# A change to a kernel

A Trainium2 kernel in raw Bass. Each change is traced through the code before it is run; then its result is given, and at the end why.

## The inputs

From the reference program:

~~~python
kernel_name = 'mk_hybrid_d1_jaxref_r8_8fe8f1'
~~~

The reference program's inputs, by name, type and shape:

~~~text
L0_attn_a_x: float32 [16, 256, 128]
L0_attn_a_Wq: float32 [128, 128]
L0_attn_a_Wk: float32 [128, 128]
L0_attn_a_Wv: float32 [128, 256]
L0_attn_a_Wg: float32 [128, 256]
L0_attn_a_gk_w1: float32 [128, 16]
L0_attn_a_gk_w2: float32 [16, 128]
L0_attn_a_gk_b2: float32 [128]
L0_attn_a_g_norm_w: float32 [64]
L0_attn_a_Wo: float32 [256, 128]
L0_attn_b_time_decay: float32 [128]
L0_attn_b_time_first: float32 [128]
L0_attn_b_w_tk: float32 [128, 128]
L0_attn_b_w_tv: float32 [128, 128]
L0_attn_b_w_tr: float32 [128, 128]
L0_attn_b_w_ck: float32 [128, 512]
L0_attn_b_w_cv: float32 [512, 128]
L0_attn_b_w_cr: float32 [128, 128]
L0_attn_b_ln1_g: float32 [128]
L0_attn_b_ln1_b: float32 [128]
L0_attn_b_ln2_g: float32 [128]
L0_attn_b_ln2_b: float32 [128]
L0_attn_b_mix_k: float32 [1, 1, 128]
L0_attn_b_mix_v: float32 [1, 1, 128]
L0_attn_b_mix_r: float32 [1, 1, 128]
L0_attn_b_cmix_k: float32 [1, 1, 128]
L0_attn_b_cmix_r: float32 [1, 1, 128]
L0_ffn_Wqkv: float32 [384, 128]
L0_ffn_bqkv: float32 [384]
L0_ffn_Wo: float32 [128, 128]
L0_ffn_bo: float32 [128]
L0_ffn_g1: float32 [128]
L0_ffn_be1: float32 [128]
L0_ffn_g2: float32 [128]
L0_ffn_be2: float32 [128]
L0_ffn_Wg: float32 [8, 128]
L0_ffn_W1: float32 [8, 128, 512]
L0_ffn_b1: float32 [8, 512]
L0_ffn_W2: float32 [8, 512, 128]
L0_ffn_b2: float32 [8, 128]
~~~

## The kernel

This version passes the check below. Parts that the changes do not touch are left out, as marked.

~~~python
from contextlib import ExitStack
import numpy as np
import concourse.bass as bass
import concourse.mybir as mybir
F32, I32, BF16 = mybir.dt.float32, mybir.dt.int32, mybir.dt.bfloat16
ALU, ACT, AX = mybir.AluOpType, mybir.ActivationFunctionType, mybir.AxisListType
P, D, SEQ, L = 128, 128, 16, 256
EPS = 1e-5
EXP_LN = "natural_log_exp_and_others"
SIG_CLAMP = 40.0
class PhaseSemaphores:
    def __init__(self, nc, ctx, tag):
        self.nc, self.tag, self.sems = nc, tag, []
        ctx.callback(self.clear)
    def __call__(self, name):
        self.sems.append(self.nc.alloc_semaphore(name=self.tag + name))
# ... lines 17 to 20 left out
def wait_apart(eng, apart, sem, value):
    eng.wait_ge(sem, value)
    if apart is not None and not isinstance(value, int):
        eng.sem_inc(apart, 1)
class Chain:
    def __init__(self, eng, sem, apart=None):
        self.eng, self.sem, self.apart, self.base, self.n = eng, sem, apart, 0, 0
    def enter(self, base):
        self.base, self.n = base, 0
    def mark(self, ins):
        self.n += 1
        ins.then_inc(self.sem, 1)
        return self.n
    def need(self, n, apart=None):
        wait_apart(self.eng, apart or self.apart, self.sem, self.base + n)
    def link(self, ins, apart=None):
        self.need(self.mark(ins), apart)
    def leave(self, steps):
        assert self.n == steps, (self.n, steps)
# ... lines 40 to 49 left out
def stats_to_mean_var(nc, dve, sem, st, mv, var_eps, base=0):
# ... lines 51 to 60 left out
EXPERTS, DF = 8, 512
REGION = SEQ * L + P
RESULTS = SEQ * L + 2 * EXPERTS * P
BLOCKS = SEQ * L // P + EXPERTS
ROW = 2 * D + 1
ROWS = EXPERTS * REGION + EXPERTS * P
def const_array():
# ... lines 68 to 74 left out
    row = lambda v: np.broadcast_to(np.asarray(v)[None, :], (P, len(v)))
# ... lines 76 to 95 left out
    C = {k: t[:, a:a + n] for k, (a, n) in CONST_COLS.items()}
# ... lines 97 to 100 left out
def gla_phase(nc, io, C, x_dram, x1_dram, load_later_weights):
    UNITS, CH = 16, 2
    GATE, SCALE, CLAMP = 1.0 / 16.0, 32.0 ** -0.5, 16.0 * 80.0
    WEIGHTS = 9
    with ExitStack() as ctx:
        sb = lambda name, shape: ctx.enter_context(nc.sbuf_tensor("gla_" + name, shape, F32))
        sem = PhaseSemaphores(nc, ctx, "gla_")
        each = lambda name, shape: [sb(f"{name}{j}", shape) for j in range(2)]
        x = sb("x", [P, UNITS * CH, D])
        wqk, wvg, w1t, w2, w12 = sb("wqk", [P, 256]), sb("wvg", [P, 512]), sb("w1t", [16, P]), sb("w2", [16, P]), sb("w12", [P, P])
        wo, won, wn, b2 = sb("wo", [P, 2, D]), sb("won", [P, 2, D]), sb("wn", [P, 1]), sb("b2", [P, 1])
        st, mv, ve, rs = each("st", [P, CH, 6]), each("mv", [P, CH, 2]), each("ve", [P, CH]), each("rs", [P, CH])
# ... lines 113 to 117 left out
        ktok, S, am = each("ktok", [P, P]), each("S", [P, 256]), each("am", [P, CH, 4, P])
# ... lines 119 to 121 left out
        ps = ctx.enter_context(nc.psum_tensor("gla_ps", [P, 8, 512], F32))
# ... lines 123 to 128 left out
        oT_ps, out_ps = ps[:, 7, :], ps[:, 7, 0:256]
# ... lines 130 to 133 left out
        s_mv, s_rs, s_h, s_hTp, s_hT, s_z, s_zl, s_dec, s_e = (sem(k) for k in (
# ... lines 135 to 140 left out
        s_sq, s_ss, s_rr, s_og, s_on, s_oTp, s_oT, s_out, s_x1, s_st = (sem(k) for k in (
            "o_squared", "o_sums", "o_rstd", "o_gated", "o_normed", "oT_psum", "oT_copied", "out_product", "x1_ready",
            "x1_stored"))
        c_dve_s, c_dve_a, c_act_a, c_act_b, c_pool_s, c_pool_c, apart = (sem(k) for k in (
            "dve_steps_statistics", "dve_steps_projections", "act_steps_projections", "act_steps_attention",
            "pool_steps_statistics", "pool_steps_output", "apart"))
        def bodies(eng, body):
            for n in range(-3, 3):
                body(n, n % 2, [n + k >= 0 for k in range(-1, 4)])
            with eng.Fori(0, (UNITS - 6) // 2) as i:
                for k in range(2):
                    body(2 * i + k + 3, (k + 1) % 2, [True] * 5)
            for n in range(UNITS - 3, UNITS + 1):
                body(n, n % 2, [n + k < UNITS for k in range(-1, 4)])
# ... lines 155 to 159 left out
        def _(sp):
            def load(n, j):
                sp.dma_start(x[:, bass.ds(n * CH, CH), :], x_dram[bass.ds(n, 1)].rearrange("s (c p) d -> p (s c) d", p=P)
                             ).then_inc(s_x[j], 16)
# ... lines 164 to 175 left out
        def _(pe):
            def body(n, j, has):
# ... lines 178 to 181 left out
                    nc.tensor.transpose(kt_ps, kt[bj][:, 0:P], C["ident"]).then_inc(s_ktp, 1)
# ... lines 183 to 185 left out
                        last = nc.tensor.transpose(hT_ps[:, P * ch:P * ch + P], h[j][:, ch, :], C["ident"])
# ... lines 187 to 248 left out
        def _(act):
            in_a, in_b = Chain(act, c_act_a), Chain(act, c_act_b)
            def body(n, j, has):
# ... lines 252 to 302 left out
        def _(pool):
            in_s, in_c = Chain(pool, c_pool_s, apart), Chain(pool, c_pool_c, apart)
            def body(n, j, has):
                d, c, b, a, s = n - 1, n, n + 1, n + 2, n + 3
                dj, bj, sj, has_d, has_c, has_b, has_a, has_s = 1 - j, 1 - j, 1 - j, *has
                in_s.enter(s)
                in_c.enter(c)
                if has_s:
                    wait_apart(pool, apart, s_mv, s + 1)
                    in_s.link(nc.gpsimd.tensor_scalar(ve[sj][:, :], mv[sj][:, :, 1], EPS, None, ALU.add))
                    nc.gpsimd.tensor_tensor(rs[sj][:, :], ve[sj][:, :], C["neg_half"][:, 0:CH], ALU.pow).then_inc(s_rs, 1)
                if has_c:
                    wait_apart(pool, apart, s_ss, c + 1)
                    in_c.link(nc.gpsimd.tensor_scalar(sv[j][:, :], ss[j][:, :], 1.0 / 64, EPS, ALU.mult, ALU.add))
                    nc.gpsimd.tensor_tensor(rr[j][:, :], sv[j][:, :], C["neg_half"][:, 0:8], ALU.pow).then_inc(s_rr, 1)
                    pool.wait_ge(s_rr, c + 1)
                    wait_apart(pool, apart, s_og, c + 1)
                    nc.gpsimd.tensor_tensor(on[j][:, :, :].rearrange("p c (g e) -> p (c g) e", e=64),
                                            og[j][:, :, :].rearrange("p c (g e) -> p (c g) e", e=64),
                                            rr[j][:, :].unsqueeze(2).to_broadcast([P, 8, 64]), ALU.mult).then_inc(s_on, 1)
                if has_b:
                    pool.wait_ge(s_gs, b + 1)
                    nc.gpsimd.tensor_tensor(gg[bj][:, :, :], gc[bj][:, :, :], gs[bj][:, :, :], ALU.mult).then_inc(s_gg, 1)
# ... lines 326 to 331 left out
        def _(dve):
            in_s, in_a = Chain(dve, c_dve_s), Chain(dve, c_dve_a)
            V = nc.vector
            def body(n, j, has):
# ... lines 336 to 397 left out
def ffn_attention(nc, io, C, F, x_dram, tag):
# ... lines 399 to 402 left out
    with ExitStack() as ctx:
        sb = lambda name, shape, dt=F32: ctx.enter_context(nc.sbuf_tensor(tag + name, shape, dt))
        sem = PhaseSemaphores(nc, ctx, tag)
        each = lambda name, shape, dt=F32: [sb(f"{name}{j}", shape, dt) for j in range(2)]
# ... lines 407 to 417 left out
        r, st, mv, ve, rst = (each("r", [P, CT, D]), each("st", [P, CT, 6]), each("mv", [P, CT, 2]), each("ve", [P, CT]),
                              each("rst", [P, CT]))
        rg, row, yT = each("rg", [P, CT, D]), each("row", [P, CT, ROW]), each("yT", [P, 256])
# ... lines 421 to 425 left out
        ps = ctx.enter_context(nc.psum_tensor(tag + "ps", [P, 8, 512], F32))
        hT_ps, q_ps, k_ps, v_ps = ps[:, 0, 0:256], ps[:, 1, 0:256], ps[:, 2, 0:256], ps[:, 2, 256:512]
        s_ps, pt_ps, pv_ps, mha_ps = ps[:, 3, 0:256], ps[:, 4, 0:256], ps[:, 5, 0:256], ps[:, 5, 256:512]
        yT_ps, lg_ps, rank_ps = ps[:, 6, 0:256], ps[:, 7, 0:16], ps[:, 7, 32:56]
        s_ends, s_pads, s_x = sem("expert_ends_ready"), sem("pads_stored"), sem("x_ready")
        s_xl = [sem(f"x_loaded{j}") for j in range(2)]
        s_smv, s_srs, s_h, s_hb, s_hTp, s_hT, s_q, s_kv, s_qx, s_kvc = (sem(k) for k in (
# ... lines 433 to 436 left out
        s_mha, s_r, s_st, s_rst, s_y, s_xc, s_yTp, s_yT = (sem(k) for k in (
# ... lines 438 to 440 left out
        c_s, c_b, c_c, c_d, c_pool_s, c_pool_c, apart = (sem(k) for k in (
            "dve_steps_s", "dve_steps_b", "dve_steps_c", "dve_steps_d", "pool_steps_s", "pool_steps_c", "apart"))
        tiles = lambda a: a.rearrange("p (c e) -> p c e", c=CT)
        def bodies(eng, body):
            for n in range(-3, 3):
                body(n, n % 2, [n + k >= 0 for k in range(-1, 4)])
            with eng.Fori(0, (UNITS - 6) // 2) as i:
                for k in range(2):
                    body(2 * i + k + 3, (k + 1) % 2, [True] * 5)
            for n in range(UNITS - 3, UNITS + 1):
                body(n, n % 2, [n + k < UNITS for k in range(-1, 4)])
# ... lines 452 to 454 left out
        def store_pads(eng, experts):
            eng.wait_ge(s_ends, 1)
            for e in experts:
                start = eng.value_load(F["tables"][0:1, 2 * BLOCKS + e:2 * BLOCKS + e + 1], min_val=0, max_val=ROWS - P)
                eng.dma_start(F["scratch_rows"][bass.ds(start, P), :], pads[:, e, :]).then_inc(s_pads, 16)
        block = ctx.enter_context(nc.Block())
        @block.sync
        def _(sp):
            by_tile = x_dram.rearrange("s (g l) d -> g l s d", l=8)
            def load(n, j):
                for t in range(CT):
                    sp.dma_start(x[:, bass.ds(n * CT + t, 1), :], by_tile[bass.ds(n * CT + t, 1)]).then_inc(s_xl[j], 16)
            def loaded(count, j):
                sp.wait_ge(s_xl[j], count)
                sp.sem_inc(s_x, 1)
# ... lines 470 to 478 left out
            sp.wait_ge(s_pads, 16 * EXPERTS)
        @block.tensor
        def _(pe):
            def body(n, j, has):
# ... lines 483 to 485 left out
                if has_d:
                    pe.wait_ge(s_yT, d + 1)
# ... lines 488 to 493 left out
                if has_a:
                    pe.wait_ge(s_h, a + 1)
                    for t in range(CT):
                        last = nc.tensor.transpose(hT_ps[:, P * t:P * t + P], h[aj][:, t, :], C["ident"])
# ... lines 498 to 514 left out
                        last = nc.tensor.transpose(pt_ps[:, P * t:P * t + P], pr[bj][:, 4 * t:4 * t + 4, :], C["ident"])
# ... lines 516 to 526 left out
                if has_b:
                    pe.wait_ge(s_px, b + 1)
                    if has_c:
                        pe.wait_ge(s_r, c + 1)
# ... lines 531 to 542 left out
                    nc.tensor.matmul(s_ps, C["ident"], mask[:, :, :], start=True, stop=False, skip_group_check=True)
# ... lines 544 to 548 left out
                if has_c:
                    pe.wait_ge(s_y, c + 1)
                    for t in range(CT):
                        last = nc.tensor.transpose(yT_ps[:, P * t:P * t + P], row[cj][:, t, 0:D], C["ident"])
                    last.then_inc(s_yTp, 1)
            bodies(pe, body)
        @block.scalar
        def _(act):
            def body(n, j, has):
                c, b, a = n, n + 1, n + 2
                cj, bj, aj = j, 1 - j, j
                has_d, has_c, has_b, has_a, has_s = has
                if has_a:
                    act.wait_ge(s_hTp, a + 1)
                    nc.scalar.activation(hT[aj][:, :], hT_ps, ACT.Copy).then_inc(s_hT, 1)
                if has_b:
                    act.wait_ge(s_sd, b + 1)
                    nc.scalar.activation(ex[bj][:, :, :], sd[bj][:, :, :], ACT.Exp, scale=SCALE).then_inc(s_ex, 1)
                if has_a:
                    act.wait_ge(s_q, a + 1)
                    for hd in range(4):
                        rows = slice(32 * hd, 32 * hd + 32)
                        last = nc.scalar.activation(qx[aj][rows, :, hd, :], q_ps[rows, :].rearrange("p (l s) -> p l s", s=16),
                                                    ACT.Identity, bias=bq[rows])
                    last.then_inc(s_qx, 1)
                if has_b:
                    act.wait_ge(s_pt, b + 1)
                    for k in range(4):
                        last = nc.scalar.activation(*pT_quarter(bj, k), ACT.Copy)
                    last.then_inc(s_px, 1)
                if has_a:
                    act.wait_ge(s_kv, a + 1)
                    nc.scalar.activation(kT[aj][:, :], k_ps, ACT.Identity, bias=bk)
                    nc.scalar.activation(v[aj][:, :, :], tiles(v_ps), ACT.Copy).then_inc(s_kvc, 1)
                if has_b:
                    act.wait_ge(s_pv, b + 1)
                    nc.scalar.activation(oT[bj][:, :, :], tiles(pv_ps), ACT.Identity, bias=bv).then_inc(s_oT, 1)
                if has_c:
                    act.wait_ge(s_yTp, c + 1)
                    nc.scalar.activation(yT[cj][:, :], yT_ps, ACT.Copy).then_inc(s_yT, 1)
                    nc.scalar.activation(row[cj][:, :, D:2 * D], x[:, bass.ds(c * CT, CT), :], ACT.Copy).then_inc(s_xc, 1)
# ... lines 590 to 593 left out
        def _(pool):
# ... lines 595 to 597 left out
            def body(n, j, has):
                d, c, b, s = n - 1, n, n + 1, n + 3
                dj, cj, bj, sj = 1 - j, j, 1 - j, 1 - j
                has_d, has_c, has_b, has_a, has_s = has
                in_s.enter(s)
                in_c.enter(c)
                if has_b:
                    pool.wait_ge(s_h, b + 1)
                    G_.tensor_tensor(hb[bj][:, :, :], h[bj][:, :, :], wide(bo), ALU.add).then_inc(s_hb, 1)
                if has_c:
                    wait_apart(pool, apart, s_st, c + 1)
                    in_c.link(G_.tensor_scalar(ve[cj][:, :], mv[cj][:, :, 1], EPS, None, ALU.add))
                    G_.tensor_tensor(rst[cj][:, :], ve[cj][:, :], C["neg_half"][:, 0:CT], ALU.pow).then_inc(s_rst, 1)
                if has_s:
                    wait_apart(pool, apart, s_smv, s + 1)
                    in_s.link(G_.tensor_scalar(sve[sj][:, :], smv[sj][:, :, 1], EPS, None, ALU.add))
                    G_.tensor_tensor(srs[sj][:, :], sve[sj][:, :], C["neg_half"][:, 0:CT], ALU.pow).then_inc(s_srs, 1)
                if has_d:
                    wait_apart(pool, apart, s_xc, d + 1)
                    wait_apart(pool, apart, s_dest, d + 1)
                    for t in range(CT):
                        G_.indirect_dma_start(F["scratch_rows"], bass.IndirectOffsetOnAxis(ap=dest[dj][:, t:t + 1], axis=0),
                                              row[dj][:, t, :], None).then_inc(s_scat[dj], 16)
# ... lines 621 to 624 left out
        def _(dve):
            in_s, in_b, in_c, in_d = (Chain(dve, k) for k in (c_s, c_b, c_c, c_d))
            V = nc.vector
            def body(n, j, has):
# ... lines 629 to 635 left out
                if has_b:
# ... lines 637 to 639 left out
                    V.tensor_tensor(sd[bj][:, :, :], scores, mx[bj][:, :].unsqueeze(2).to_broadcast([P, 8, 32]),
                                    ALU.subtract).then_inc(s_sd, 1)
# ... lines 642 to 658 left out
                if has_c:
                    dve.wait_ge(s_mha, c + 1)
                    dve.wait_ge(s_hb, c + 1)
                    V.tensor_tensor(r[cj][:, :, :], tiles(mha_ps), hb[cj][:, :, :], ALU.add).then_inc(s_r, 1)
                    dve.wait_ge(s_r, c + 1)
# ... lines 664 to 668 left out
                    last.then_inc(s_st, 1)
# ... lines 670 to 677 left out
                if has_c:
                    dve.wait_ge(s_st, c + 1)
# ... lines 680 to 682 left out
                if has_d:
                    dve.wait_ge(s_rank, d + 1)
                    in_d.link(V.tensor_tensor(rk[dj][:, :, :], tiles(rank_ps[:, 0:16]),
                                              base[dj][:, :].unsqueeze(1).to_broadcast([P, CT, EXPERTS]), ALU.add))
# ... lines 687 to 692 left out
                if has_c:
                    if not isinstance(n, int) or n >= 2:
                        dve.wait_ge(s_scat[cj], (n - cj) * 8 * CT)
                    V.tensor_copy(row[cj][:, :, 2 * D:ROW], C["token"][:, bass.ds(c * CT, CT)].unsqueeze(2))
                    dve.wait_ge(s_rst, c + 1)
                    in_c.need(last)
                    for t in range(CT):
                        mine = V.scalar_tensor_tensor(row[cj][:, t, 0:D], rg[cj][:, t, :], rst[cj][:, t:t + 1], be1,
                                                      ALU.mult, ALU.add)
                    mine.then_inc(s_y, 1)
                if has_s:
# ... lines 704 to 706 left out
                    for t in range(CT):
                        mine = V.tensor_scalar(h[sj][:, t, :], x[:, s * CT + t, :], smv[sj][:, t, 0:1], srs[sj][:, t:t + 1],
                                               ALU.subtract, ALU.mult)
                    mine.then_inc(s_h, 1)
            V.tensor_copy(base[0][:, :], C["region_start"])
            bodies(dve, body)
            routing_tables(nc, dve, C, F, base[0], sb, sem, s_ends)
def routing_tables(nc, dve, C, F, base, sb, sem, s_ends):
    s = sem("table_steps")
    count = [0]
    def link(ins):
        count[0] += 1
        ins.then_inc(s, 1)
        dve.wait_ge(s, count[0])
    n_f, n_i, nb_i, nb, cum = (sb("t_n", [P, EXPERTS]), sb("t_ni", [P, EXPERTS], I32), sb("t_nbi", [P, EXPERTS], I32),
                               sb("t_nb", [P, EXPERTS]), sb("t_cum", [P, EXPERTS]))
    skip, past, pskip = sb("t_skip", [P, EXPERTS]), sb("t_past", [P, BLOCKS, EXPERTS]), sb("t_ps", [P, BLOCKS, EXPERTS])
    expert, rows = sb("t_e", [P, BLOCKS]), sb("t_r", [P, BLOCKS])
    nc.vector.tensor_copy(F["tables"][0:1, 2 * BLOCKS:2 * BLOCKS + EXPERTS], base[0:1, :]).then_inc(s_ends, 1)
    link(nc.vector.tensor_tensor(n_f[:, :], base[:, :], C["region_start"], ALU.subtract))
    link(nc.vector.tensor_scalar(n_i[:, :], n_f[:, :], float(P - 1), None, ALU.add))
    link(nc.vector.tensor_scalar(nb_i[:, :], n_i[:, :], 7, None, ALU.logical_shift_right))
    link(nc.vector.tensor_copy(nb[:, :], nb_i[:, :]))
    link(nc.vector.tensor_tensor_scan(cum[:, :], C["ones"][:, 0:EXPERTS], nb[:, :], 0.0, ALU.mult, ALU.add))
    link(nc.vector.tensor_scalar(skip[:, :], nb[:, :], -float(P), float(REGION), ALU.mult, ALU.add))
    shape = [P, BLOCKS, EXPERTS]
    block = C["block"].unsqueeze(2).to_broadcast(shape)
    link(nc.vector.tensor_tensor(past[:, :, :], block, cum[:, :].unsqueeze(1).to_broadcast(shape), ALU.is_ge))
    link(nc.vector.tensor_tensor(pskip[:, :, :], past[:, :, :], skip[:, :].unsqueeze(1).to_broadcast(shape), ALU.mult))
    link(nc.vector.tensor_reduce(expert[:, :], past[:, :, :], AX.X, ALU.add))
    link(nc.vector.tensor_reduce(rows[:, :], pskip[:, :, :], AX.X, ALU.add))
    link(nc.vector.tensor_scalar(F["tables"][0:1, 0:BLOCKS], expert[0:1, :], float(EXPERTS - 1), None, ALU.min))
    link(nc.vector.scalar_tensor_tensor(F["tables"][0:1, BLOCKS:2 * BLOCKS], C["block"][0:1, :], float(P), rows[0:1, :],
                                        ALU.mult, ALU.add))
# ... lines 741 to 747 stand in the diff
        sb = lambda name, shape, dt=F32: ctx.enter_context(nc.sbuf_tensor(tag + name, shape, dt))
# ... lines 749 to 925 stand in the diff
    LIM = 30.0
    DVE_EVEN, DVE_ODD, DVE_A, DVE_B, DVE_C, ACT_B, ACT_D, POOL_C = 4, 2, 1, 7, 5, 4, 2, 2
    with ExitStack() as ctx:
        sb = lambda name, shape, dt=F32: ctx.enter_context(nc.sbuf_tensor("rk_" + name, shape, dt))
        sem = PhaseSemaphores(nc, ctx, "rk_")
        each = lambda names, shape: ([sb(f"{name}{j}", shape) for j in range(2)] for name in names.split())
        x = sb("x", [P, UNITS * CT, D])
        wk, wv, wr, wcr, wck, cols = (W[k] for k in ("w_tk", "w_tv", "w_tr", "w_cr", "w_ck", "rwkv_cols"))
        wcv = W["w_cv"].rearrange("p (f d) -> p f d", d=D)
        ln1g, ln1b, ln2g, ln2b, mixk, mixv, mixr, cmixk, cmixr, decay, first = (cols[:, k:k + 1] for k in range(11))
        U = sb("U", [P, 1])
        TWO = 2 * CT
        sst, smv = sb("sst", [P, TWO, 6]), sb("smv", [P, TWO, 2])
        sve, rs1, t1, t2, rs2, rs12, nm12, rs1u, nm1 = (sb(k, [P, TWO]) for k in (
            "sve", "rs1", "t1", "t2", "rs2", "rs12", "nm12", "rs1u", "nm1"))
        u, hn = each("u hn", [P, CT, D])
        hT, = each("hT", [P, L + 1])
        dh, xk, xv, xr = each("dh xk xv xr", [P, L])
        m, Q, wkv = each("m Q wkv", [P, L + 1])
        mu, muc, X, Xi, e1, e2, lnQ, lam, G, Gi, al, bv, vs = each("mu muc X Xi e1 e2 lnQ lam G Gi al bv vs", [P, L])
        lw, sw, rc, re, rl, sr = each("lw sw rc re rl sr", [P, L])
        d1, d2, yv, ry = each("d1 d2 yv ry", [P, L])
        xp, h2, xs = each("xp h2 xs", [P, CT, D])
        st, = each("st", [P, CT, 6])
        mv, = each("mv", [P, CT, 2])
        ve, rst, nm = each("ve rst rnm", [P, CT])
        h2T, = each("h2T", [P, L + 1])
        dh2, ck, cr = each("dh2 ck cr", [P, L])
        rk, kk = each("rk kk", [P, FC, L])
        cc, ce, cl, sc = each("cc ce cl sc", [P, L])
        o, = each("o", [P, CT, D])
        ps = ctx.enter_context(nc.psum_tensor("rk_ps", [P, 8, 512], F32))
        hT_ps, k_ps, r_ps, v_ps = ps[:, 0, 0:256], ps[:, 1, 0:256], ps[:, 1, 256:512], ps[:, 2, 0:256]
        w_ps, h2T_ps = ps[:, 3, 0:256], ps[:, 3, 256:512]
        kk_ps, kv_ps, cr_ps = ps[:, 4:6, :], ps[:, 6, 0:256], ps[:, 7, 0:256]
        s_U, s_set, s_store = (sem(k) for k in ("first_exp", "bounds_set", "stored"))
# ... lines 962 to 968 left out
        s_d2, s_yv, s_ry, s_wp, s_st, s_rst, s_nm, s_h2, s_h2Tp, s_h2T, s_cmix, s_xs = (sem(k) for k in (
            "d2_ready", "y_ready", "ry_ready", "w_psum", "xp_stats", "xp_rstd", "xp_norm_ready", "h2_ready", "h2T_psum",
            "h2T_copied", "cmixed", "x_plus_xp"))
        s_kk, s_relu, s_kk2, s_crp, s_kv, s_cc, s_sc, s_o, s_out = (sem(k) for k in (
# ... lines 973 to 975 left out
        c_even, c_odd, c_a, c_b, c_c, c_act_b, c_act_d, c_pool, c_pool_s, apart = (sem(k) for k in (
# ... lines 977 to 979 left out
        def pair_of(a, pair):
            return a // 2 if isinstance(a, int) else pair - 1
        def bodies(eng, body):
            def whole(n):
                a = n + 3
                pair = a // 2 + 1
                body(n, n % 2, [0 <= n + k < UNITS for k in range(-1, 4)], pair if pair < UNITS // 2 else None)
            for n in range(-3, 1):
                whole(n)
            with eng.Fori(0, (UNITS - 6) // 2) as i:
                body(2 * i + 1, 1, [True] * 5, i + 3)
                body(2 * i + 2, 0, [True] * 5, i + 3)
            for n in range(UNITS - 5, UNITS + 1):
                whole(n)
        block = ctx.enter_context(nc.Block())
        @block.sync
        def _(sp):
            def load(n, j):
                sp.dma_start(x[:, bass.ds(n * CT, CT), :], x_dram[bass.ds(n, 1)].rearrange("s (c p) d -> p (s c) d", p=P)
                             ).then_inc(s_x[j], 16)
            for j in range(2):
                load(j, j)
            with sp.Fori(0, UNITS // 2 - 1) as i:
                for j in range(2):
                    sp.wait_ge(s_x[j], 16 * i + 16)
                    load(2 * i + 2 + j, j)
            with sp.Fori(0, UNITS) as n:
                sp.wait_ge(s_out, n + 1)
                sp.dma_start(out_dram[bass.ts(n, 1)].rearrange("s (c p) d -> p (s c) d", p=P),
                             x[:, bass.ts(n, CT), :]).then_inc(s_store, 16)
            sp.wait_ge(s_store, 16 * UNITS)
        @block.tensor
        def _(pe):
            def body(n, j, has, pair):
# ... lines 1014 to 1019 left out
                        last = nc.tensor.transpose(hT_ps[:, P * t:P * t + P], hn[aj][:, t, :], C["ident"])
# ... lines 1021 to 1033 left out
                        last = nc.tensor.transpose(w_ps[:, P * t:P * t + P], ry[cj][:, P * t:P * t + P], C["ident"])
# ... lines 1035 to 1043 left out
                        last = nc.tensor.transpose(h2T_ps[:, P * t:P * t + P], h2[cj][:, t, :], C["ident"])
# ... lines 1045 to 1065 left out
        def _(act):
# ... lines 1067 to 1071 left out
            def body(n, j, has, pair):
# ... lines 1073 to 1077 left out
                if has_b:
                    act.wait_ge(s_kvr, b + 1)
                    nc.scalar.activation(vs[bj][:, :], v_ps, ACT.Copy).then_inc(s_vs, 1)
# ... lines 1081 to 1087 left out
                if has_a:
                    act.wait_ge(s_hTp, a + 1)
                    nc.scalar.activation(hT[aj][:, 1:L + 1], hT_ps, ACT.Identity, bias=ln1b, scale=ln1g).then_inc(s_hT, 1)
# ... lines 1091 to 1094 left out
                if has_d:
                    act.wait_ge(s_kk, d + 1)
                    nc.scalar.activation(rk[dj][:, :, :].rearrange("p f t -> p (f t)"), kk_ps.rearrange("p b t -> p (b t)"),
                                         ACT.Relu).then_inc(s_relu, 1)
# ... lines 1099 to 1124 left out
                if has_a:
                    if not isinstance(n, int) or n > -2:
                        wait_apart(act, apart, s_st, a - 1)
# ... lines 1128 to 1134 left out
            nc.scalar.activation(U[:, :], first, ACT.Exp).then_inc(s_U, 1)
# ... lines 1136 to 1138 left out
        def _(pool):
            in_c, in_s = Chain(pool, c_pool, apart), Chain(pool, c_pool_s, apart)
            G_ = nc.gpsimd
            def rstd1(pair):
# ... lines 1143 to 1145 left out
                G_.tensor_tensor(rs1[:, :], sve[:, :], C["neg_half"][:, 0:TWO], ALU.pow).then_inc(s_rs1, 1)
            def square(dj, f):
                part = rk[dj][:, f:f + FC // 2, :]
                G_.tensor_tensor(kk[dj][:, f:f + FC // 2, :], part, part, ALU.mult).then_inc(s_kk2, 1)
            def rstd2(pair):
                pool.wait_ge(s_var2, pair + 1)
                G_.tensor_tensor(rs2[:, :], t1[:, :], C["neg_half"][:, 0:TWO], ALU.pow).then_inc(s_rs2, 1)
            def body(n, j, has, pair):
                e, d, c, b, a = n - 1, n, n + 1, n + 2, n + 3
                ej, dj, cj = 1 - j, j, 1 - j
                has_e, has_d, has_c, has_b, has_a = has
                in_c.enter(c * POOL_C)
                if has_c:
                    pool.wait_ge(s_d2, c + 1)
                    pool.wait_ge(s_vs, c + 1)
                    in_c.link(G_.tensor_tensor(yv[cj][:, :], d2[cj][:, :], vs[cj][:, :], ALU.add))
                    wait_apart(pool, apart, s_sr, c + 1)
                    G_.tensor_tensor(ry[cj][:, :], yv[cj][:, :], sr[cj][:, :], ALU.mult).then_inc(s_ry, 1)
                if has_e:
                    pool.wait_ge(s_o, e + 1)
                    wait_apart(pool, apart, s_xs, e + 1)
                    G_.tensor_tensor(x[:, bass.ds(e * CT, CT), :], o[ej][:, :, :], xs[ej][:, :, :], ALU.add
                                     ).then_inc(s_out, 1)
                if has_d:
                    pool.wait_ge(s_relu, d + 1)
                    square(dj, 0)
                if has_c:
                    wait_apart(pool, apart, s_st, c + 1)
                    in_c.link(G_.tensor_scalar(ve[cj][:, :], mv[cj][:, :, 1], EPS, None, ALU.add))
                    G_.tensor_tensor(rst[cj][:, :], ve[cj][:, :], C["neg_half"][:, 0:CT], ALU.pow).then_inc(s_rst, 1)
                if has_d:
                    square(dj, FC // 2)
                if pair is not None:
                    if j == 1:
                        rstd1(pair)
                    else:
                        rstd2(pair)
                if has_c:
                    G_.tensor_tensor(xs[cj][:, :, :], xp[cj][:, :, :], x[:, bass.ds(c * CT, CT), :], ALU.add
                                     ).then_inc(s_xs, 1)
# ... lines 1186 to 1196 left out
        def _(dve):
# ... lines 1198 to 1226 left out
            def body(n, j, has, pair):
# ... lines 1228 to 1323 left out
def ffn_state(nc, ctx):
    t = lambda name, shape, dt=F32: ctx.enter_context(nc.sbuf_tensor("ffn_" + name, shape, dt))
    all_weights, weights = weights_side_by_side(nc, ctx, "ffn")
    return dict(weights=weights, all_weights=all_weights, w2=t("w2", [P, EXPERTS * DF // P * D]),
                tables=t("tables", [1, 2 * BLOCKS + EXPERTS], I32), pads=t("pads", [P, EXPERTS, ROW]),
# ... lines 1329 to 1331 left out
                scratch_rows=nc.dram_tensor("scratch_rows", [ROWS, ROW], F32, kind="Internal").ap())
def start_of_program(nc, io, C, F):
    with nc.Block() as block:
        @block.sync
        def _(sp):
            sp.dma_start(C["tensor"][:, :], io["consts"]).then_inc(C["loaded"], C["loads"])
        @block.gpsimd
        def _(pool):
# ... lines 1340 to 1350 left out
def behind_the_first_layer(nc, C, F, loaded, loads):
    with nc.Block() as block:
        @block.sync
        def _(sp):
            sp.wait_ge(loaded, loads)
        @block.vector
        def _(dve):
# ... lines 1358 to 1360 left out
def hybrid_layers(nc, io, out_rows):
    with ExitStack() as ctx:
        C = load_consts(nc, ctx, io)
        F = ffn_state(nc, ctx)
# ... lines 1365 to 1378 left out
def laid_out(inputs):
# ... lines 1380 to 1383 left out
    w1b = np.concatenate([f["W1"].transpose(1, 0, 2), f["b1"].reshape(EXPERTS, fc, P).transpose(2, 0, 1),
# ... lines 1385 to 1395 left out
    io = {
# ... lines 1397 to 1404 left out
def kernel(**inputs):
# ... lines 1406 to 1408 left out
    arrays, io = {}, {}
    for name, array in laid_out({k: np.asarray(v) for k, v in inputs.items()}).items():
        arrays[f"in_{name}_dram"] = array
        io[name] = nc.dram_tensor(f"in_{name}_dram", array.shape, mybir.dt.from_np(array.dtype),
# ... lines 1413 to 1417 left out
~~~

## The check

Each version is built for the chip and then run in the instruction-level simulator with its race detector on. The run must end, and the outputs must be finite and agree with the reference within bounds. A version can fail by a data race, a semaphore race, a deadlock, NaN or inf, wrong values, a read of memory that it has not written, or a refusal by the build. The simulator fills memory that was never written with NaN and refuses most reads of bytes that still belong to an earlier tile.

## Change 1, to the kernel above

~~~diff
--- before.py
+++ after.py
@@ -741,7 +741,7 @@
 def ffn_experts(nc, io, C, F, out_rows, tag):
     LANES = 4
     TURNS = BLOCKS // LANES
-    assert TURNS * LANES == BLOCKS
+    assert TURNS * LANES == BLOCKS and TURNS % 2 == 0
     FC = DF // P
     WCOLS = DF + FC + P
     with ExitStack() as ctx:
@@ -749,177 +749,180 @@
         sem = PhaseSemaphores(nc, ctx, tag)
         lanes = range(LANES)
         each = lambda name, shape, dt=F32: [sb(f"{name}{j}", shape, dt) for j in lanes]
-        w2 = F["w2"]
-        g2, be2 = F["weights"]["g2"], F["weights"]["be2"]
-        row, yT, wst = each("row", [P, ROW]), each("yT", [P, P]), each("wst", [P, WCOLS])
-        hh, r, st, mv, ve, rst = (each("hh", [P, FC, P]), each("r", [P, D]), each("st", [P, 6]), each("mv", [P, 2]),
-                                  each("ve", [P, 1]), each("rst", [P, 1]))
-        yb, xb, rg, z, to = (each("yb", [P, D]), each("xb", [P, D]), each("rg", [P, D]), each("z", [P, D]),
-                             each("to", [P, 1], I32))
-        number = each("number", [P, 1])
+        both = lambda name, shape, dt=F32: [each(f"{name}{k}_", shape, dt) for k in range(2)]
+        w2, g2, be2 = F["w2"], F["weights"]["g2"], F["weights"]["be2"]
+        row, wst = both("row", [P, ROW]), both("wst", [P, WCOLS])
+        hh, yb, xb, to = both("hh", [P, FC, P]), both("yb", [P, D]), both("xb", [P, D]), both("to", [P, 1], I32)
+        yT, r, st, rg, z = each("yT", [P, P]), each("r", [P, D]), each("st", [P, 6]), each("rg", [P, D]), each("z", [P, D])
+        mv, ve, rst = sb("mv", [P, LANES, 2]), sb("ve", [P, LANES]), sb("rst", [P, LANES])
         ps = ctx.enter_context(nc.psum_tensor(tag + "ps", [P, 8, 512], F32))
         hh_ps = [ps[:, 2 * j, :] for j in lanes]
         yT_ps = [ps[:, 2 * j + 1, 0:P] for j in lanes]
         out_ps = [ps[:, 2 * j + 1, 256:256 + D] for j in lanes]
-        (s_yTp, s_yT, s_h, s_hr, s_yb, s_xb, s_to, s_out, s_st, s_rst, s_z) = (sem(k) for k in (
-            "yT_psum", "yT_copied", "hidden_product", "hidden_ready", "y_plus_bias", "x_plus_bias", "place_ready", "out_product",
-            "r_stats", "r_rstd", "z_ready"))
+        s_yTp, s_yT, s_h, s_hr, s_out = (sem(k) for k in (
+            "yT_psum", "yT_copied", "hidden_product", "hidden_ready", "out_product"))
+        s_yb, s_xb, s_to, s_r, s_st, s_rg, s_z = (sem(k) for k in (
+            "y_plus_bias", "x_plus_bias", "place_ready", "r_ready", "r_sums", "r_scaled", "z_ready"))
+        s_mv, s_ve, s_rst, apart = (sem(k) for k in ("r_stats", "r_variance", "r_rstd", "apart"))
         s_store = [sem(f"z_stored{j}") for j in lanes]
-        s_wst = [sem(f"weights_staged{j}") for j in lanes]
-        s_load = [sem(f"y_loaded{j}") for j in lanes]
-        c_dve, c_pool, apart = sem("dve_steps"), sem("pool_steps"), sem("apart")
-        DVE_TURN, POOL_TURN = 3 * LANES, LANES
-        units = lambda i: [(j, i * LANES + j) for j in lanes]
-        expert = lambda eng, b: eng.value_load(F["tables"][0:1, bass.ds(b, 1)], min_val=0, max_val=EXPERTS - 1)
-        first_row = lambda eng, b: eng.value_load(F["tables"][0:1, bass.ds(b + BLOCKS, 1)], min_val=0, max_val=ROWS - P)
+        s_wst = [[sem(f"weights_staged{k}_{j}") for j in lanes] for k in range(2)]
+        s_load = [[sem(f"rows_loaded{k}_{j}") for j in lanes] for k in range(2)]
         by_sync, by_act = range(0, LANES // 2), range(LANES // 2, LANES)
-        def load(eng, j, b):
-            eng.dma_start(row[j][:, :], F["scratch_rows"][bass.ds(first_row(eng, b), P), :]).then_inc(s_load[j], 16)
-        def load_ahead(eng, own, i):
-            for j, b in units(i):
+        def units(n):
+            return [(j, n * LANES + j) for j in lanes]
+        def times16(n, k):
+            return (n - k) * 8 + 16
+        def bodies(eng, body):
+            for n in range(-2, 1):
+                body(n, n % 2, [n + t >= 0 for t in range(3)])
+            with eng.Fori(0, (TURNS - 4) // 2) as i:
+                for k in (1, 0):
+                    body(2 * i + 2 - k, k, [True] * 3)
+            for n in range(TURNS - 3, TURNS):
+                body(n, n % 2, [n + t < TURNS for t in range(3)])
+        def expert(eng, b):
+            return eng.value_load(F["tables"][0:1, bass.ds(b, 1)], min_val=0, max_val=EXPERTS - 1)
+        def load(eng, k, j, b):
+            first = eng.value_load(F["tables"][0:1, bass.ds(b + BLOCKS, 1)], min_val=0, max_val=ROWS - P)
+            eng.dma_start(row[k][j][:, :], F["scratch_rows"][bass.ds(first, P), :]).then_inc(s_load[k][j], 16)
+        def load_over(eng, own, n, k):
+            for j, b in units(n):
                 if j in own:
                     eng.wait_ge(s_yTp, b + 1)
                     eng.wait_ge(s_to, b + 1)
-                    load(eng, j, b + LANES)
+                    load(eng, k, j, b + 2 * LANES)
         block = ctx.enter_context(nc.Block())
         @block.sync
         def _(sp):
-            def turn(i, more):
-                for j, b in units(i):
-                    if more:
+            def stage(k, j, b):
+                sp.dma_start(wst[k][j][:, :], io["w1b"][bass.ds(expert(sp, b), 1)].rearrange("e p w -> p (e w)")
+                             ).then_inc(s_wst[k][j], 16)
+            def body(n, k, has):
+                has_n, has_next, has_ahead = has
+                if has_n and has_ahead:
+                    load_over(sp, by_sync, n, k)
+                    for j, b in units(n):
                         sp.wait_ge(s_hr, b + 1)
                         sp.wait_ge(s_yb, b + 1)
-                        stage(j, b + LANES)
-                if more == 2:
-                    load_ahead(sp, by_sync, i + 1)
-            def stage(j, b):
-                sp.dma_start(wst[j][:, :], io["w1b"][bass.ds(expert(sp, b), 1)].rearrange("e p w -> p (e w)")
-                             ).then_inc(s_wst[j], 16)
-            for j in by_sync:
-                load(sp, j, j)
-            for j, b in units(0):
-                stage(j, b)
-            load_ahead(sp, by_sync, 0)
-            with sp.Fori(0, TURNS - 2) as i:
-                turn(i, 2)
-            turn(TURNS - 2, 1)
-            turn(TURNS - 1, 0)
+                        stage(k, j, b + 2 * LANES)
+            for k in range(2):
+                for j in by_sync:
+                    load(sp, k, j, LANES * k + j)
+                for j in lanes:
+                    stage(k, j, LANES * k + j)
+            bodies(sp, body)
         @block.gpsimd
         def _(pool):
-            chain = Chain(pool, c_pool, apart)
-            def turn(i, first=False):
-                for j, b in units(i):
-                    wait_apart(pool, apart, s_st, b + 1)
-                    chain.link(nc.gpsimd.tensor_scalar(ve[j][:, :], mv[j][:, 1:2], EPS, None, ALU.add))
-                    nc.gpsimd.tensor_tensor(rst[j][:, :], ve[j][:, :], C["neg_half"][:, 0:1], ALU.pow).then_inc(s_rst, 1)
-                for j, b in units(i):
-                    wait_apart(pool, apart, s_z, b + 1)
-                    nc.gpsimd.indirect_dma_start(out_rows, bass.IndirectOffsetOnAxis(ap=to[j][:, 0:1], axis=0),
-                                                 z[j][:, :], None).then_inc(s_store[j], 16)
-            with pool.Fori(0, TURNS) as i:
-                chain.enter(i * POOL_TURN)
-                turn(i)
-                chain.leave(POOL_TURN)
+            def body(n, k, has):
+                if has[0]:
+                    wait_apart(pool, apart, s_mv, n + 1)
+                    nc.gpsimd.tensor_scalar(ve[:, :], mv[:, :, 1], EPS, None, ALU.add).then_inc(s_ve, 1)
+                    wait_apart(pool, apart, s_ve, n + 1)
+                    nc.gpsimd.tensor_tensor(rst[:, :], ve[:, :], C["neg_half"][:, 0:LANES], ALU.pow).then_inc(s_rst, 1)
+                    for j, b in units(n):
+                        wait_apart(pool, apart, s_z, b + 1)
+                        nc.gpsimd.indirect_dma_start(out_rows, bass.IndirectOffsetOnAxis(ap=to[k][j][:, 0:1], axis=0),
+                                                     z[j][:, :], None).then_inc(s_store[j], 16)
+            bodies(pool, body)
             for j in lanes:
                 pool.wait_ge(s_store[j], 16 * TURNS)
         @block.tensor
         def _(pe):
-            def to_yT(j, i):
-                pe.wait_ge(s_load[j], 16 * i + 16)
-                nc.tensor.transpose(yT_ps[j], row[j][:, 0:D], C["ident"]).then_inc(s_yTp, 1)
-            def turn(i, more):
-                experts = []
-                for j, b in units(i):
-                    experts.append(expert(pe, b))
-                    pe.wait_ge(s_yT, b + 1)
-                    pe.wait_ge(s_wst[j], 16 * i + 16)
-                    for f in range(FC):
-                        last = nc.tensor.matmul(hh_ps[j][:, P * f:P * f + P], wst[j][:, P * f:P * f + P], yT[j][:, :],
-                                                start=True, stop=True)
-                    last.then_inc(s_h, 1)
-                for j, b in units(i):
-                    pe.wait_ge(s_hr, b + 1)
-                    for f in range(FC):
-                        last = nc.tensor.matmul(out_ps[j], hh[j][:, f, :], w2[:, bass.ds(experts[j] * (FC * D) + f * D, D)],
-                                                start=(f == 0), stop=(f == FC - 1))
-                    last.then_inc(s_out, 1)
-                if more:
-                    for j, b in units(i):
-                        pe.wait_ge(s_st, b + 1)
-                        to_yT(j, i + 1)
-            for j in lanes:
-                to_yT(j, 0)
-            with pe.Fori(0, TURNS - 1) as i:
-                turn(i, True)
-            turn(TURNS - 1, False)
+            def body(n, k, has):
+                has_n, has_next, has_ahead = has
+                experts = [expert(pe, b) for j, b in units(n)] if has_n else []
+                if has_next:
+                    for j, b in units(n + 1):
+                        pe.wait_ge(s_yT, b + 1)
+                        pe.wait_ge(s_wst[1 - k][j], times16(n + 1, 1 - k))
+                        if has_n:
+                            pe.wait_ge(s_hr, b - LANES + 1)
+                        for f in range(FC):
+                            last = nc.tensor.matmul(hh_ps[j][:, P * f:P * f + P], wst[1 - k][j][:, P * f:P * f + P],
+                                                    yT[j][:, :], start=True, stop=True)
+                        last.then_inc(s_h, 1)
+                if has_n:
+                    for j, b in units(n):
+                        pe.wait_ge(s_hr, b + 1)
+                        for f in range(FC):
+                            last = nc.tensor.matmul(out_ps[j], hh[k][j][:, f, :],
+                                                    w2[:, bass.ds(experts[j] * (FC * D) + f * D, D)],
+                                                    start=(f == 0), stop=(f == FC - 1))
+                        last.then_inc(s_out, 1)
+                if has_ahead:
+                    for j, b in units(n + 2):
+                        pe.wait_ge(s_load[k][j], times16(n + 2, k))
+                        if has_n:
+                            pe.wait_ge(s_r, b - 2 * LANES + 1)
+                        elif has_next:
+                            pe.wait_ge(s_yT, b - LANES + 1)
+                        nc.tensor.transpose(yT_ps[j], row[k][j][:, 0:D], C["ident"]).then_inc(s_yTp, 1)
+            bodies(pe, body)
         @block.scalar
         def _(act):
-            def copy_yT(i):
-                for j, b in units(i):
-                    act.wait_ge(s_yTp, b + 1)
-                    nc.scalar.activation(yT[j][:, :], yT_ps[j], ACT.Copy).then_inc(s_yT, 1)
-            def turn(i, more):
-                for j, b in units(i):
-                    act.wait_ge(s_h, b + 1)
-                    for f in range(FC):
-                        last = nc.scalar.activation(hh[j][:, f, :], hh_ps[j][:, P * f:P * f + P], ACT.Relu,
-                                                    bias=wst[j][:, DF + f:DF + f + 1])
-                    last.then_inc(s_hr, 1)
-                if more:
-                    copy_yT(i + 1)
-                if more == 2:
-                    load_ahead(act, by_act, i + 1)
-            for j in by_act:
-                load(act, j, j)
+            def body(n, k, has):
+                has_n, has_next, has_ahead = has
+                if has_n and has_ahead:
+                    load_over(act, by_act, n, k)
+                if has_next:
+                    for j, b in units(n + 1):
+                        act.wait_ge(s_h, b + 1)
+                        for f in range(FC):
+                            last = nc.scalar.activation(hh[1 - k][j][:, f, :], hh_ps[j][:, P * f:P * f + P], ACT.Relu,
+                                                        bias=wst[1 - k][j][:, DF + f:DF + f + 1])
+                        last.then_inc(s_hr, 1)
+                if has_ahead:
+                    for j, b in units(n + 2):
+                        act.wait_ge(s_yTp, b + 1)
+                        nc.scalar.activation(yT[j][:, :], yT_ps[j], ACT.Copy).then_inc(s_yT, 1)
+            for k in range(2):
+                for j in by_act:
+                    load(act, k, j, LANES * k + j)
             act.preload_act_table_set(EXP_LN)
-            copy_yT(0)
-            load_ahead(act, by_act, 0)
-            with act.Fori(0, TURNS - 2) as i:
-                turn(i, 2)
-            turn(TURNS - 2, 1)
-            turn(TURNS - 1, 0)
+            bodies(act, body)
         @block.vector
         def _(dve):
-            chain = Chain(dve, c_dve)
             V = nc.vector
-            def open_rows(i, again=True):
-                for j, b in units(i):
-                    dve.wait_ge(s_load[j], 16 * i + 16)
-                    dve.wait_ge(s_wst[j], 16 * i + 16)
-                    V.tensor_tensor(yb[j][:, :], row[j][:, 0:D], wst[j][:, DF + FC:WCOLS], ALU.add).then_inc(s_yb, 1)
-                    if again:
-                        dve.wait_ge(s_z, b - LANES + 1)
-                    V.tensor_tensor(xb[j][:, :], row[j][:, D:2 * D], be2, ALU.add).then_inc(s_xb, 1)
-                    V.tensor_copy(number[j][:, :], row[j][:, 2 * D:ROW]).then_inc(s_to, 1)
-            def turn(i, more, first=False):
-                for j, b in units(i):
-                    dve.wait_ge(s_out, b + 1)
-                    dve.wait_ge(s_yb, b + 1)
-                    chain.link(V.tensor_tensor(r[j][:, :], out_ps[j], yb[j][:, :], ALU.add))
-                    chain.link(V.bn_stats(st[j][:, :], r[j][:, :]), apart)
-                    V.bn_aggr(mv[j][:, :], st[j][:, :]).then_inc(s_st, 1)
-                for j, b in units(i):
-                    dve.wait_ge(s_rst, b + 1)
-                    dve.wait_ge(s_xb, b + 1)
-                    chain.link(V.scalar_tensor_tensor(rg[j][:, :], r[j][:, :], mv[j][:, 0:1], g2, ALU.subtract,
-                                                      ALU.mult))
-                    if not first:
-                        dve.wait_ge(s_store[j], 16 * i)
-                    dve.wait_ge(s_to, b + 1)
-                    V.tensor_copy(to[j][:, :], number[j][:, :])
-                    V.scalar_tensor_tensor(z[j][:, :], rg[j][:, :], rst[j][:, 0:1], xb[j][:, :], ALU.mult, ALU.add
-                                           ).then_inc(s_z, 1)
-                if more:
-                    open_rows(i + 1)
-            open_rows(0, False)
-            turn(0, True, True)
-            chain.leave(DVE_TURN)
-            with dve.Fori(1, TURNS - 1) as i:
-                chain.enter(i * DVE_TURN)
-                turn(i, True)
-                chain.leave(DVE_TURN)
-            chain.enter((TURNS - 1) * DVE_TURN)
-            turn(TURNS - 1, False)
+            def body(n, k, has):
+                has_n, has_next, has_ahead = has
+                if has_n:
+                    for j, b in units(n):
+                        dve.wait_ge(s_out, b + 1)
+                        dve.wait_ge(s_yb, b + 1)
+                        V.tensor_tensor(r[j][:, :], out_ps[j], yb[k][j][:, :], ALU.add).then_inc(s_r, 1)
+                    for j, b in units(n):
+                        dve.wait_ge(s_r, b + 1)
+                        V.bn_stats(st[j][:, :], r[j][:, :]).then_inc(s_st, 1)
+                    wait_apart(dve, apart, s_st, n * LANES + LANES)
+                    for j in lanes:
+                        last = V.bn_aggr(mv[:, j, :], st[j][:, :])
+                    last.then_inc(s_mv, 1)
+                if has_next:
+                    for j, b in units(n + 1):
+                        dve.wait_ge(s_load[1 - k][j], times16(n + 1, 1 - k))
+                        dve.wait_ge(s_wst[1 - k][j], times16(n + 1, 1 - k))
+                        V.tensor_tensor(yb[1 - k][j][:, :], row[1 - k][j][:, 0:D], wst[1 - k][j][:, DF + FC:WCOLS], ALU.add
+                                        ).then_inc(s_yb, 1)
+                        if not isinstance(n, int) or n > 0:
+                            dve.wait_ge(s_z, b - 2 * LANES + 1)
+                        V.tensor_tensor(xb[1 - k][j][:, :], row[1 - k][j][:, D:2 * D], be2, ALU.add).then_inc(s_xb, 1)
+                if has_n:
+                    dve.wait_ge(s_rst, n + 1)
+                    for j, b in units(n):
+                        V.scalar_tensor_tensor(rg[j][:, :], r[j][:, :], mv[:, j, 0:1], g2, ALU.subtract, ALU.mult
+                                               ).then_inc(s_rg, 1)
+                for j in lanes:
+                    if not isinstance(n, int) or n > 0:
+                        dve.wait_ge(s_store[j], 16 * n)
+                    if has_next:
+                        V.tensor_copy(to[1 - k][j][:, :], row[1 - k][j][:, 2 * D:ROW]).then_inc(s_to, 1)
+                    if has_n:
+                        b = n * LANES + j
+                        dve.wait_ge(s_rg, b + 1)
+                        dve.wait_ge(s_xb, b + 1)
+                        V.scalar_tensor_tensor(z[j][:, :], rg[j][:, :], rst[:, j:j + 1], xb[k][j][:, :], ALU.mult, ALU.add
+                                               ).then_inc(s_z, 1)
+            bodies(dve, body)
 def rwkv_phase(nc, C, W, x_dram, out_dram):
     UNITS, CT = SEQ, 2
     FC = DF // P
~~~

### Trace

1. The diff, hunk by hunk.
 - The assert adds `TURNS % 2 == 0`.
 - Buffers: `row`, `wst`, `hh`, `yb`, `xb`, `to` get two sets of four lanes; `mv`, `ve`, `rst` become one tile across lanes; `number` goes.
 - Semaphores: `s_wst` and `s_load` double; `s_r`, `s_rg`, `s_mv`, `s_ve` are added; `c_dve`, `c_pool` go. `apart` stays.
 - PSUM map unchanged: `hh_ps[j]` in bank 2j, `yT_ps[j]` and `out_ps[j]` both in bank 2j+1.
 - All five engines are rewritten as `body(n, k, has)` under `bodies`: turn n finishes, n+1 runs the hidden product, n+2 is transposed.

2. Trip counts. `BLOCKS` = 32 + 8 = 40 and `TURNS` = 10, so the assert holds. The prologue is n = -2, -1, 0 with `has` = FFT, FTT, TTT. `Fori` runs 3 trips: n = 1,2 / 3,4 / 5,6, with k = 1,0. The tail is n = 7 (TTT), 8 (TTF), 9 (TFF). Each k equals n mod 2, so set selection is consistent.

3. DMA counts. `times16(n, k)` gives 16 for turns 0 and 1, 32 for turns 2 and 3, and 8·8+16 = 80 for turns 8 and 9. Turns 0 and 1 are loaded up front; `load_over` runs for n = 0..7 and fetches turns 2..9, five loads per semaphore. Could two loads on one semaphore be in flight together? The reload waits `s_yTp` and `s_to` of turn n, and PE and DVE passed the old `s_load` value before producing those. `stage` waits `s_hr` and `s_yb`, which follow the `s_wst` waits likewise. One in flight each, as the Trainium skill's DMA page asks.

4. Row and weight reuse. `row[k][j]` is read by the transpose (`s_yTp`) and by the DVE adds and the `to` copy, whose last member raises `s_to`. `wst[k][j]` is read by the PE product (before `s_h`, hence before `s_hr`), by ACT's bias (`s_hr`) and by `yb` (`s_yb`). Those waits cover every reader.

5. Pool. `s_mv >= n + 1` precedes the `ve` write, and `s_ve >= n + 1` precedes the power. Is `rst` overwritten while DVE uses it? Pool passes `s_z` of all four lanes of turn n before body n+1. `mv` of the next turn is written after DVE has waited `s_rst >= n + 1`, which follows Pool's read. Both operands are SBUF, and `mv[:, :, 1]` has shape [P, 4], matching `ve` and `rst`.

6. DVE reads after writes. `yb` to `r` goes by `s_yb`; `r` to `bn_stats` by `s_r`; `st` to `bn_aggr` by `s_st >= 4n+4`; `rg` and `xb` to `z` by `s_rg` and `s_xb`. These waits matter, since the Trainium skill's VectorE page says the DRAIN after each DVE op does not make a same-engine read-after-write safe. `s_store[j] >= 16 * n` at body n means turns 0..n-1 have been stored, so `z[j]` and `to[1-k][j]` (last used by turn n-1) are free. For n = 0 nothing precedes.

7. Deadlock? ACT body n first waits `s_to` of turn n, raised in DVE body n-1, which needs `s_out` of turn n-1 from PE body n-1. That PE body needs `s_yT` of n and `s_hr` of n-1, both from ACT body n-2. PE's transpose of n+2 needs the load issued at the start of ACT or SP body n, and `s_r` of n from DVE's first loop after `s_out` of n. Each dependence points to an earlier position; no cycle shows.

8. PSUM bank 2j: the hidden product of n+1 waits `s_hr, b - LANES + 1`, so ACT has read turn n out of it. First trip, n = -1, writes fresh banks. Turn 9 in body 8 waits for turn 8's reads. That bank is guarded throughout.

9. PSUM bank 2j+1, against ACT. The copy of `yT_ps` for turn n+2 is made in ACT body n. PE's next `out_ps` write in that bank is in body n+1, after waiting `s_yT` of n+2 for every lane. In body 9 there is no such wait, but turn 9 was copied before body 8's hidden product passed `s_yT`. ACT is out of the bank.

10. PSUM bank 2j+1, against DVE. DVE reads `out_ps[j]` in `V.tensor_tensor(r[j][:, :], out_ps[j], yb[k][j][:, :], ALU.add).then_inc(s_r, 1)`. What orders that read of turn n before PE writes `out_ps[j]` for turn n+1? The output loop itself waits only `pe.wait_ge(s_hr, b + 1)`. The one wait on `s_r` in PE is inside `if has_ahead`: `pe.wait_ge(s_r, b - 2 * LANES + 1)`.
 - n = 0: transposing turn 2, b = 8..11, waits `s_r` 1..4, all of turn 0. The output of turn 1 follows in body 1. Ordered.
 - n = 4: b = 24..27 waits 17..20, turn 4. Ordered.
 - n = 7: b = 36..39 waits 29..32, turn 7. The output of turn 8 is covered.
 - n = 8: `has_ahead` is 10 < 10, false. The block is skipped, so 33..36 is never awaited.
 - n = 9: PE waits `s_hr` 37..40 and writes `out_ps[j]` for turn 9 with `start=True`.

11. Could another wait carry the read of turn 8 to PE? `s_hr` of turn 9 comes from ACT body 8, which skips `load_over` (`has_ahead` false) and waits only `s_h` of turn 9. PE raises that in body 8 before it issues the outputs of turn 8, so it cannot imply the later DVE read. ACT's preceding work, the copy of turn 9's `yT`, depends on PE body 7 and reaches only `s_r` 32. Body 8's other waits, `s_yT` 37..40, `s_wst` 80 and `s_hr` 33..36, rest on SP and ACT work from bodies 7 and 6. PE body 9 holds only expert loads and `s_hr`. No path passes through `s_r` 33..36.

12. Consequence: after `s_out` 33 DVE may read bank 1 for turn 8 lane 0 while PE, finished with turn 8's other lanes, writes the same 128 columns for turn 9. Lanes 1 to 3 repeat it in banks 3, 5, 7. The Trainium skill's PSUM page requires a semaphore guard between a TensorE write and a VectorE read in one bank. The removed code had `pe.wait_ge(s_st, b + 1)` before each next turn's transposes, its last turn included; moving transposes two turns ahead made the guard end one turn too soon.

13. Weighing. Space: the lane buffers come to roughly 60 KiB per partition; the full total cannot be formed because other tiles are left out. No earlier fault was found in counts, reuse or progress. The missing order holds on every schedule, whatever the actual timing; wrong values would need PE to overtake DVE by chance. Expected: the race detector reports PE's turn-9 output product against DVE's turn-8 read of `out_ps`.

Verdict before the run: it fails with a data race (chance of passing: 5 in 100).

### Result

The version failed with a data race.

~~~text
PsumBankConflict: PSUM bank conflict (core 0): PE WRITE(experts1_ps) and the earlier DVE READ(experts1_ps) both use PSUM bank 1, partitions 0-31, and nothing orders them: the earlier instruction is DVE instruction #1136 and engine PE is only synchronized with DVE instructions through #1107.
Prior Instruction I-6003 : DVE TensorTensor wait:S[experts1_y_plus_bias]>=33 out=[dt.float32@experts1_r0_set:[[128, 128], [1, 128]]] in=[dt.float32@experts1_ps_set+768:[[4096, 128], [1, 128]], dt.float32@experts1_yb0_0_set:[[128, 128], [1, 128]]] op=AluOpType.add  update:S[experts1_r_ready]++1
Current Instruction I-5103 :  PE Matmult out=[dt.float32@experts1_ps_set+768:[[4096, 128], [1, 128]]] in=[dt.float32@ffn_w2_set:R[PE_tmp_5101][[4096, 128], [1, 128]], dt.float32@experts1_hh1_0_set:[[512, 128], [1, 128]]] start_tensor_calc=True stop_tensor_calc=False tile_size=(128, 128) tile_position=(0, 0) 
~~~

## Trying a fix

Step 10 found this fault. DVE I-6003, waiting for count 33, reads turn 8, lane 0 in bank 1; PE I-5103, reading `hh1_0`, writes turn 9. PE is synchronized only through #1107, before #1136. The repair supplies `s_r` 33 to 36 before those writes.

~~~diff
--- before.py
+++ after.py
@@ -845,4 +845,6 @@
                     for j, b in units(n):
                         pe.wait_ge(s_hr, b + 1)
+                        if not has_ahead:
+                            pe.wait_ge(s_r, b - LANES + 1)
                         for f in range(FC):
                             last = nc.tensor.matmul(out_ps[j], hh[k][j][:, f, :],
~~~

Body 9 now waits for `s_r` 33 to 36, lane by lane, before it writes `out_ps`. Body 8 repeats the wait for 29 to 32, already met. DVE raises 33 to 36 after the outputs of turn 8, which PE issued in body 8, so no cycle arises. No buffer or count changes. The remaining risk is a second conflict or a wrong value hidden behind the first report; none was found in the printed lines. Chance of passing: 88 in 100.

The patched version passed the check.

The pass confirms that `s_r` 33 to 36 closes the reported conflict and that no second fault hid behind it; the patched version was not run on a chip. The patch cures the fault. In body 8 its wait for 29 to 32 repeats what body 7 already awaited, so it adds no order there. In body 9 it gives up only the unsafe overlap, and the two-turn lookahead stays.

## Why change 1 failed

The deciding rule is the simulator's, and the Trainium skill's PSUM page agrees: a TensorE write and a VectorE read on one bank and quadrant need a semaphore guard.

In the earlier kernel `pe.wait_ge(s_st, b + 1)`, ahead of every next-turn transpose, protected the bank.

A chip does not arbitrate; if the two overlap, it raises `PSUM_COLLISION` and the read mostly returns wrong data. How often they overlap was not measured.

The trace in hindsight. Steps 10 and 11 decided it, and their conclusions hold.

Step 11 is loose in one detail: "rest on SP and ACT work from bodies 7 and 6". ACT body 7 raises both `s_yT` 37..40 and `s_hr` 33..36, and SP body 7 issues the load that brings `s_wst` to 80. Body 6 lies behind them only indirectly: that load, for one, first awaits `s_hr` 29..32 from ACT body 6. Step 7 is inexact too: in `load_over` ACT body n waits `s_yTp` of turn n before `s_to`. PE raises it in body n-2, so that dependence also points back.

The patched version settles, for the simulator, the trace's checks on buffer reuse, deadlock and space.

To carry over. When a software pipeline moves a PSUM-release wait into a stage that runs ahead, evaluate that stage's flag in the last bodies. Each remaining TensorE write must still be ordered after another engine's earlier read of the same bank and quadrant, for example by a wait on that reader's count or on a later count that implies it.
